# A change to a kernel

A Trainium2 kernel in raw Bass. Each change is traced through the code before it is run; then its result is given, and at the end why.

## The inputs

From the reference program:

~~~python
kernel_name = 'mk_xattn_seq_d1_seqx_r8_61e8bb'
~~~

The reference program's inputs, by name, type and shape:

~~~text
x: float32 [8, 256, 256]
ctx_2048: float32 [8, 1601, 256]
mask_BxS2_bf1: bool [8, 1601]
L0_xattn_ln1_w: float32 [256]
L0_xattn_ln1_b: float32 [256]
L0_xattn_q_w: float32 [256, 256]
L0_xattn_q_b: float32 [256]
L0_xattn_k_w: float32 [256, 256]
L0_xattn_k_b: float32 [256]
L0_xattn_v_w: float32 [256, 256]
L0_xattn_v_b: float32 [256]
L0_xattn_cproj_w: float32 [256, 256]
L0_xattn_cproj_b: float32 [256]
L0_xattn_ln2_w: float32 [256]
L0_xattn_ln2_b: float32 [256]
L0_xattn_fc_w: float32 [256, 1024]
L0_xattn_fc_b: float32 [1024]
L0_xattn_proj_w: float32 [1024, 256]
L0_xattn_proj_b: float32 [256]
~~~

## The kernel

This version passes the check below. Parts that the changes do not touch are left out, as marked.

~~~python
from contextlib import ExitStack
import numpy as np
import concourse.bass as bass
from concourse import mybir
F32 = mybir.dt.float32
F32R = mybir.dt.float32r
BF16 = mybir.dt.bfloat16
U8 = mybir.dt.uint8
I32 = mybir.dt.int32
ALU = mybir.AluOpType
ACT = mybir.ActivationFunctionType
AX = mybir.AxisListType
P = 128
B, LQ, LK, D = 8, 256, 1601, 256
H, HD = 16, 16
INNER = 4 * D
KC = D // P
TOK = B * LQ // P
QT = LQ // P
KT = -(-LK // P)
KP = KT * P
TAIL = LK - (KT - 1) * P
HG = 4
SLOTS = H // HG
HM = P // HD
VW = HD + 1
NT = [3, 3, 3, 4]
CH = len(NT)
T0 = [sum(NT[:c]) for c in range(CH)]
NK = [min(LK, (T0[c] + NT[c]) * P) - T0[c] * P for c in range(CH)]
NKE = [n + n % 2 for n in NK]
NKM = max(NKE)
CHUNK = [c for c in range(CH) for _ in range(NT[c])]
HALF = P // 2
NJ = HG // 2
MASKROW, MAXROW = 3 * HD, 3 * HD + 1
# ... lines 37 to 42 left out
NTG = B * LQ // TG
TT = TG // P
NI = INNER // P
QG = HG * LQ
PBUF = 4
# ... lines 48 to 53 stand in the diff
          15: (1, 0, 0), 17: (1, 0, 1), 21: (1, 1, 0), 23: (1, 1, 1)}
ROWS_AT = {5: (0, 2), 11: (0, 3), 19: (1, 0), 25: (1, 1)}
TURN_AT = {1: SLOTS - 1, 8: 0, 14: 1, 21: 2}
ATT_AT, CPROJ_AT, XT_AT, Q_AT = 2, 3, 4, 5
XSUMS_AT = {6 + i: 2 * QT + i for i in range(TOK - 2 * QT)}
YN_AT, YT_AT = 13, 16
STRADDLE = (7, 20)
HEAD_K = [(mt, c) for mt in range(2) for c in range(CH)]
HEAD_MAX = [(s, j) for s in range(2) for j in range(NJ)]
# ... lines 63 to 88 left out
def k_use(b, mt, c):
    return HEAD_K.index((mt, c)) if b == 0 else kb_use(b - 1, pair_of(K_AT, (mt, c)))
def v_use(b, kt):
    return HEAD_X.index(f"v{kt}") if b == 0 else xb_use(b - 1, pair_of(V_AT, kt))
# ... lines 93 to 100 left out
def build(nc, x, ctx_t, mask, w_kv, w_qc, fc, pj, cols, rows, ident, out):
    stack = ExitStack()
    with stack:
        def sb(name, shape, dt, where=stack):
            return where.enter_context(nc.sbuf_tensor(name, shape, dt))
        def sem(name):
            return stack.enter_context(nc.semaphore(name))
        k_scr = nc.dram_tensor("k_scr", [B, 2, 2, P, KP], F32).ap()
        v_scr = nc.dram_tensor("v_scr", [B, P, SLOTS, KT * HG * VW], F32).ap()
# ... lines 110 to 113 left out
        O = stack.enter_context(nc.psum_tensor("O", [P, 2, 512], F32))
        MB = stack.enter_context(nc.psum_tensor("MB", [P, 512], F32))
        XB = stack.enter_context(nc.psum_tensor("XB", [P, 512], F32))
        KB = O[:, 1, :]
        idn = sb("idn", [P, P], F32)
        hid = sb("hid", [P, TOK, D], F32)
        good = sb("good", [P, QT, HG], F32)
# ... lines 121 to 124 left out
        mv = sb("mv", [P, TOK, 2], F32)
        rs = sb("rs", [P, 4, TOK], F32)
        mv1 = sb("mv1", [P, TOK, 2], F32)
        rs1 = sb("rs1", [P, 4, TOK], F32)
        cols_s = sb("cols_s", [P, 20], F32)
        rows_s = sb("rows_s", [P, 3, D], F32)
        w_qc_s = sb("w_qc_s", [P, 2, KC, D], F32)
        some = sb("some", [P, B], F32)
# ... lines 133 to 139 stand in the diff
        ones = sb("ones", [2, LQ], F32)
        some_b = sb("some_b", [B, 2], F32)
        ln1_w, ln1_b, ln2_w, ln2_b = (cols_s[:, 2 * i:2 * i + 2] for i in range(4))
# ... lines 143 to 145 left out
        kst = sb("kst", [P, SLOTS, NJ, KP], F32R, mid)
        qst = sb("qst", [P, SLOTS, NJ, LQ], F32R, mid)
        kst_d, qst_d = kst[:].bitcast(F32), qst[:].bitcast(F32)
        mid.close()
        last = ExitStack()
# ... lines 151 to 156 left out
        vsl = sb("vsl", [P, 2, SLOTS, KT, HG * VW], F32)
        pr = sb("pr", [P, PBUF, QG], F32)
        w_raw = pr[:, 0, :].rearrange("p (a k d) -> p a k d", a=2, k=KC)
        mk_u = pr[0:B, 1, :].bitcast(U8)[:, 0:LK]
        mk_f = pr[0:B, 2:4, :].rearrange("p a n -> p (a n)")[:, 0:LK]
        early = ExitStack()
        w_hi = sb("w_hi", [P, 2, KC, D], F32R, early)
        w_lo = sb("w_lo", [P, 2, KC, D], F32R, early)
# ... lines 165 to 176 stand in the diff
        fc_hi = sb("fc_hi", [P, KC, INNER], F32R, late)
        fc_lo = sb("fc_lo", [P, KC, INNER], F32R, late)
        pj_hi = sb("pj_hi", [P, NI, D], F32R, late)
        pj_lo = sb("pj_lo", [P, NI, D], F32R, late)
        y_hi = sb("y_hi", [P, 2, KC, TG], F32R, late)
        y_lo = sb("y_lo", [P, 2, KC, TG], F32R, late)
        late.close()
        yn = fc_raw[:].rearrange("p k (a d) -> p (k a) d", d=D).rearrange("p (a t) d -> p a t d", a=2)
        yT = pj_raw[:].rearrange("p (a k u) d -> p a k (u d)", a=2, k=KC)
# ... lines 186 to 192 stand in the diff
        pads_set, w_split, mask_steps = map(sem, ("pads_set", "w_split", "mask_steps"))
        hi_done, lo_done, kh_done, qh_done, ql_done = map(sem, ("hi_done", "lo_done", "kh_done", "qh_done", "ql_done"))
        ln_steps, ln_root = sem("ln_steps"), sem("ln_root")
        good_steps, good_ready, flag_done = map(sem, ("good_steps", "good_ready", "flag_done"))
        xn_done, xb_done, xagain_done = map(sem, ("xn_done", "xb_done", "xagain_done"))
        o_zeroed, again_zeroed = sem("o_zeroed"), sem("again_zeroed")
        mlpw_hi, mlpw_lo = sem("mlpw_hi"), sem("mlpw_lo")
        kb_ready, kb_taken, mb_ready, mb_taken, xb_ready, xb_taken = map(
            sem, ("kb_ready", "kb_taken", "mb_ready", "mb_taken", "xb_ready", "xb_taken"))
        ONE = 1
        def section(name):
            s = Section()
            s.slot_in = [sem(f"{name}_slot_in{i}") for i in range(SLOTS)]
            s.mrow_in = [sem(f"{name}_mrow_in{i}") for i in range(SLOTS)]
            s.scores_done = sem(f"{name}_scores_done")
            s.exp_done = sem(f"{name}_exp_done")
            s.o_ready = sem(f"{name}_o_ready")
            s.o_taken = sem(f"{name}_o_taken")
            s.rec_done = sem(f"{name}_rec_done")
            s.h_steps = sem(f"{name}_h_steps")
            s.var_done = sem(f"{name}_var_done")
            s.root_done = sem(f"{name}_root_done")
            s.rstd_steps = sem(f"{name}_rstd_steps")
            s.yn_done = sem(f"{name}_yn_done")
            s.yt_ready = sem(f"{name}_yt_ready")
            s.yt_done = sem(f"{name}_yt_done")
            s.yhi_done = sem(f"{name}_yhi_done")
            s.ylo_done = sem(f"{name}_ylo_done")
            s.fc_ready = sem(f"{name}_fc_ready")
            s.g_done = sem(f"{name}_g_done")
            s.ghi_done = sem(f"{name}_ghi_done")
            s.glo_done = sem(f"{name}_glo_done")
            s.pj_ready = sem(f"{name}_pj_ready")
            s.ob_half = sem(f"{name}_ob_half")
            s.ob_done = sem(f"{name}_ob_done")
            s.out_done = [sem(f"{name}_out_done{i}") for i in range(2)]
            return s
        first = section("first")
        whole = section("whole")
        max_ready, max_taken, mx_done, x_ready, x_taken = map(
            sem, ("max_ready", "max_taken", "mx_done", "x_ready", "x_taken"))
        USES = HG * len(ALLKEYS) + 1
        XU = SLOTS + 2
        HEAD = TOK - QT
        XA_VAR = 4 * QT + 1
        XB0 = XA_VAR + 5
        XB_VAR = XB0 + 2 * (TOK - 2 * QT) + 1
        def failed(eng):
            eng.wait_ge(flag_done, 1)
            return eng.If(eng.value_load(flag[0:1, 0:1], min_val=0, max_val=1) < 1)
        block = stack.enter_context(nc.Block())
# ... lines 244 to 252 stand in the diff
                              ).then_inc(s_.slot_in[s], 16)
                eng.dma_start(kst_d[r0 + MASKROW:r0 + MASKROW + 1, s, :, 0:LK],
                              mask_scr[bass.ds(b, 1), :].unsqueeze(1).broadcast_to([1, NJ, LK])
                              ).then_inc(s_.slot_in[s], 16)
                for r, copies in ((0, 2), (1, 1)):
                    eng.dma_start(qst_d[r0 + 2 * HD * r:r0 + 2 * HD * r + copies * HD, s, :, :].rearrange("p j q -> p (j q)"),
                                  q_scr[bass.ds(b, 1), s // 2, r].rearrange("o (d h) q -> o d (h q)", h=HM)[
                                      :, :, h0 * LQ:(h0 + NJ) * LQ].broadcast_to([copies, HD, NJ * LQ])
# ... lines 261 to 276 stand in the diff
                    sp.dma_start(q_scr[b, mt].rearrange("r p q -> p r q"), qpart[:, mt, :, :].bitcast(F32)
                                 ).then_inc(q_out, 16)
            def send_rows(s_, b, s):
                for g_ in range(2):
                    r = g_ * HALF + MAXROW
                    sp.dma_start(qst_d[r:r + 1, s, :, :], mrow[NJ * g_:NJ * g_ + NJ, s % 2, :].bitcast(F32)
                                 ).then_inc(s_.mrow_in[s], 16)
# ... lines 284 to 302 stand in the diff
            load_ctx(sp, 0, 1)
            load_ctx(sp, 0, 2)
            sp.dma_start(w_qc_s[:], w_qc).then_inc(wqc_in, 16)
            load_ctx(sp, 0, 3)
            sp.dma_start(hid[:, 2 * QT:TOK, :], x[2 * QT:TOK].rearrange("n p d -> p n d")).then_inc(xrest_in, 16)
            sp.wait_ge(mask_steps, 4)
            sp.dma_start(some_scr.rearrange("o b -> b o"), some_b[:, 1:2]).then_inc(some_out, 16)
            sp.dma_start(mask_scr, mk_f).then_inc(mask_out, 16)
# ... lines 311 to 342 stand in the diff
                first_rows(b, 2)
# ... lines 344 to 371 stand in the diff
                    sp.wait_ge(s_.ob_done, t + 1)
                    sp.dma_start(out[t * P:(t + 1) * P, :], ob[:, t % 2, :]).then_inc(s_.out_done[t % 2], 16)
# ... lines 374 to 383 stand in the diff
                    for s in range(SLOTS):
                        fill(sp, whole, b, s)
                        sp.dma_start(vsl[:, 0, s, :, :].rearrange("p t w -> p (t w)"),
                                     v_scr[bass.ds(b, 1), :, s, :].rearrange("o p w -> (o p) w")).then_inc(whole.slot_in[s], 16)
                    for s in range(SLOTS):
                        sp.wait_ge(max_taken, ONE + USES * (SLOTS * b + s + 1))
                        send_rows(whole, b, s)
                store_out(whole)
        @block.gpsimd
        def _(pool):
            nc.gpsimd.memset(ones[:], 1.0).then_inc(pads_set, 1)
            pool.wait_ge(pads_set, 1)
            nc.gpsimd.memset(ones[0:1, :], -MASKED).then_inc(pads_set, 1)
# ... lines 397 to 403 stand in the diff
                nc.gpsimd.memset(vsl[64:TAIL, par, :, KT - 1, :], 1.0).then_inc(pads_set, 1)
                pool.wait_ge(pads_set, before + 3)
            def c_high(b, c):
# ... lines 407 to 409 left out
            def c_low(b, c):
                pool.wait_ge(hi_done, CH * b + c + 1)
                n = NKE[c]
                nc.gpsimd.tensor_tensor(c_lo[:, c, :, 0:n], cT[:, c, :, 0:n], c_hi[:, c, :, 0:n].bitcast(F32),
                                        ALU.subtract).then_inc(lo_done, 1)
            def x_bias(b):
                pool.wait_ge(xn_done, b + 1)
# ... lines 417 to 427 stand in the diff
                for c in range(CH):
                    pool.wait_ge(kb_ready, k_use(b - 1, 1, c) + 1)
                    pool.wait_ge(xb_ready, v_use(b - 1, T0[c] + NT[c] - 1) + 1)
                    c_high(b, c)
                    c_low(b, c)
                x_bias(b)
            pool.wait_ge(mlpw_in, 32)
            nc.gpsimd.tensor_copy(fc_hi[:], fc_raw[:]).then_inc(mlpw_hi, 1)
            nc.gpsimd.tensor_copy(pj_hi[:], pj_raw[:]).then_inc(mlpw_hi, 1)
            pool.wait_ge(mlpw_hi, 2)
            nc.gpsimd.tensor_tensor(fc_lo[:], fc_raw[:], fc_hi[:].bitcast(F32), ALU.subtract).then_inc(mlpw_lo, 1)
            nc.gpsimd.tensor_tensor(pj_lo[:], pj_raw[:], pj_hi[:].bitcast(F32), ALU.subtract).then_inc(mlpw_lo, 1)
            def y_low(s_):
                for c in range(NTG):
                    pool.wait_ge(s_.yhi_done, c + 1)
                    if c >= 2:
                        pool.wait_ge(s_.fc_ready, NI * (c - 1))
                    nc.gpsimd.tensor_tensor(y_lo[:, c % 2], yT[:, c % 2], y_hi[:, c % 2].bitcast(F32),
# ... lines 446 to 451 stand in the diff
                y_low(whole)
        @block.scalar
        def _(act):
            act.dma_start(mk_u, mask).then_inc(mask_in, 16)
            act.dma_start(cols_s[:], cols).then_inc(cols_in, 16)
            act.dma_start(rows_s[:], rows.partition_broadcast(P)).then_inc(rows_in, 16)
            act.dma_start(idn[:], ident).then_inc(idn_in, 16)
            def high(c):
                act.wait_ge(ctx_in[c], 16)
                nc.scalar.activation(c_hi[:, c, :, 0:NKE[c]], cT[:, c, :, 0:NKE[c]], ACT.Copy).then_inc(hi_done, 1)
            def x_root(t0, t1, steps):
                act.wait_ge(ln_steps, steps)
                nc.scalar.activation(rs1[:, 1, t0:t1], rs1[:, 0, t0:t1], ACT.Sqrt).then_inc(ln_root, 1)
# ... lines 465 to 467 left out
            def exponential(s_, b, n):
                act.wait_ge(s_.scores_done, STEPS * b + n + 1)
                nc.scalar.activation(pr[:, n % PBUF, :], S[:, 2 * (n % 2):2 * (n % 2) + 2, :]
                                     .rearrange("p a n -> p (a n)"), ACT.Exp).then_inc(s_.exp_done, 1)
            def y_t(s_, c):
                for k in range(KC):
                    act.wait_ge(s_.yt_ready, KC * c + k + 1)
# ... lines 475 to 478 left out
            def gelus(s_):
                for c in range(NTG):
                    for i in range(NI):
# ... lines 482 to 485 left out
                        nc.scalar.activation(g[:, j % 2, :], S[:, j % 4, :], ACT.Gelu_apprx_tanh,
                                             bias=fcb_s[:, i:i + 1]).then_inc(s_.g_done, 1)
                        if i == 6 and c + 1 < NTG:
# ... lines 489 to 502 stand in the diff
                        h_root(first, 0, 0, HEAD)
                    if b == B - 1 and n == 2 * YT_AT + 4:
                        act.wait_ge(mlpw_lo, 2)
# ... lines 506 to 516 left out
        def _(dve):
            for s_ in (first, whole):
                dve.sem_inc(s_.h_steps, ONE)
            dve.sem_inc(max_taken, ONE)
            dve.sem_inc(x_taken, ONE)
            dve.sem_inc(whole.o_taken, ONE)
            dve.wait_ge(wkv_in, 16)
            nc.vector.tensor_copy(w_hi[:], w_raw).then_inc(w_split, 1)
# ... lines 525 to 532 stand in the diff
                nc.vector.tensor_scalar(mk_f, mk_f, some_b[:, 0:1], MASKED, ALU.subtract, ALU.mult).then_inc(mask_steps, 1)
                nc.vector.tensor_scalar(some_b[:, 1:2], some_b[:, 0:1], SCALE, None, ALU.mult).then_inc(mask_steps, 1)
            def newton(rs_, steps, before, root, roots):
                dve.wait_ge(root, roots)
                nc.vector.reciprocal(rs_[2], rs_[1]).then_inc(steps, 1)
                dve.wait_ge(steps, before + 1)
                nc.vector.tensor_tensor(rs_[3], rs_[0], rs_[2], ALU.mult).then_inc(steps, 1)
                dve.wait_ge(steps, before + 2)
                nc.vector.tensor_tensor(rs_[3], rs_[3], rs_[2], ALU.mult).then_inc(steps, 1)
                dve.wait_ge(steps, before + 3)
                nc.vector.tensor_scalar(rs_[3], rs_[3], -0.5, 1.5, ALU.mult, ALU.add).then_inc(steps, 1)
                dve.wait_ge(steps, before + 4)
                nc.vector.tensor_tensor(rs_[2], rs_[2], rs_[3], ALU.mult).then_inc(steps, 1)
                dve.wait_ge(steps, before + 5)
            def x_stats(n):
                nc.vector.bn_stats(st[:, n, :], hid[:, n, :]).then_inc(ln_steps, 1)
            def x_moments(t0, t1, steps):
                dve.wait_ge(ln_steps, steps)
                for n in range(t0, t1):
                    nc.vector.bn_aggr(mv1[:, n, :], st[:, n, :]).then_inc(ln_steps, 1)
                dve.wait_ge(ln_steps, steps + t1 - t0)
                nc.vector.tensor_scalar(rs1[:, 0, t0:t1], mv1[:, t0:t1, 1], EPS, None, ALU.add).then_inc(ln_steps, 1)
            def x_normalise(b):
                for q in range(QT):
                    n = QT * b + q
                    last = nc.vector.tensor_scalar(xn[:, q, :], hid[:, n, :], mv1[:, n, 0:1], rs1[:, 2, n:n + 1],
                                                   ALU.subtract, ALU.mult)
# ... lines 560 to 568 stand in the diff
                dve.wait_ge(kh_done, u + 1)
                nc.vector.scalar_tensor_tensor(out=kpart[:, i, 1, 0:n], in0=KB[:, 0:n], scalar=bk_s[:, mt:mt + 1],
                                               in1=kpart[:, i, 0, 0:n].bitcast(F32), op0=ALU.add, op1=ALU.subtract
                                               ).then_inc(kb_taken, 1)
            def v_evac(b, kt):
                m = TAIL if kt == KT - 1 else P
                if kt == 0:
                    dve.wait_ge(pads_set, 7 if b == 0 else 10)
                    if b >= 2:
                        dve.wait_ge(v_out, 16 * (b - 1))
                dve.wait_ge(xb_ready, v_use(b, kt) + 1)
                nc.vector.tensor_tensor(
                    vsl[0:m, b % 2, :, kt, :].rearrange("p s (h w) -> p s h w", w=VW)[:, :, :, 0:HD],
                    XB[0:m, 0:D].rearrange("p (s h d) -> p s h d", s=SLOTS, d=HD),
                    bv_s[0:m, :].rearrange("p (s h d) -> p s h d", s=SLOTS, d=HD), ALU.add).then_inc(xb_taken, 1)
            def xt_evac(use):
                dve.wait_ge(xb_ready, use + 1)
# ... lines 586 to 588 left out
                last.then_inc(xb_taken, 1)
            def q_evac(b, use):
                dve.wait_ge(some_in, 16)
                dve.wait_ge(xb_ready, use + 1)
# ... lines 593 to 595 left out
                last.then_inc(xb_taken, 1)
                if b > 0:
                    dve.wait_ge(q_out, 32 * b)
                dve.wait_ge(xb_taken, use + 1)
                nc.vector.tensor_copy(qpart[:, :, 0, :], qf[:]).then_inc(qh_done, 1)
# ... lines 601 to 603 left out
            def max_evac(s, j, kb, mb):
# ... lines 605 to 608 left out
                nc.vector.tensor_reduce(mx[:, s % 2, :, NJ + j], KB.rearrange("p (q k) -> p q k", q=QT), AX.X, ALU.max,
                                        negate=True).then_inc(kb_taken, 1)
            def rows_evac(b, s, mb):
                if b > 0 or s >= 2:
                    dve.wait_ge(first.mrow_in[(s + 2) % SLOTS], 32 * (b if s < 2 else b + 1))
                dve.wait_ge(mb_ready, mb + 1)
# ... lines 615 to 621 stand in the diff
                if s_ is first:
                    dve.wait_ge(good_steps, n + 1)
                    nc.vector.scalar_tensor_tensor(out=good[:], in0=ot[:, :, :, HD], scalar=LARGE, in1=good[:],
                                                   op0=ALU.is_lt, op1=ALU.mult).then_inc(good_steps, 1)
                dve.wait_ge(s_.rec_done, n + 1)
                return nc.vector.tensor_tensor(
                    att[:, :, s * HG * HD:(s + 1) * HG * HD].rearrange("p q (h d) -> p q h d", d=HD),
                    ot[:, :, :, 0:HD], rec[:].unsqueeze(3).broadcast_to([P, QT, HG, HD]), ALU.mult)
            def divide(b, s, use):
                dve.wait_ge(xb_ready, use + 1)
                quotient(first, SLOTS * b + s, s).then_inc(xb_taken, 1)
            def att_evac(use):
                dve.wait_ge(xb_ready, use + 1)
                nc.vector.tensor_copy(attT[:].rearrange("p k q -> p (k q)"), XB[:, :]).then_inc(xb_taken, 1)
# ... lines 636 to 640 left out
            def hidden(b, use):
                rows_ = slice(QT * b, QT * b + QT)
                dve.wait_ge(xb_done, b + 1)
                dve.wait_ge(xb_ready, use + 1)
                nc.vector.tensor_tensor(hid[:, rows_, :], XB[:, :].rearrange("p (q d) -> p q d", q=QT), hid[:, rows_, :],
                                        ALU.add).then_inc(xb_taken, 1)
                dve.wait_ge(xb_taken, use + 1)
                h_stats(first, b)
            def moments(s_, t0, t1, before):
                for n in range(t0, t1):
                    nc.vector.bn_aggr(mv[:, n, :], st[:, n, :]).then_inc(s_.rstd_steps, 1)
                dve.wait_ge(s_.rstd_steps, before + t1 - t0)
                nc.vector.tensor_scalar(rs[:, 0, t0:t1], mv[:, t0:t1, 1], EPS, None, ALU.add).then_inc(s_.var_done, 1)
            def rs_rows(r, t0, t1):
                return [r[:, i, t0:t1] for i in range(4)]
            def normalise(s_, t):
                if t >= 2:
                    dve.wait_ge(s_.yt_ready, KC * (t - 1))
# ... lines 659 to 662 left out
            def y_high(s_, c):
                dve.wait_ge(s_.yt_done, KC * (c + 1))
# ... lines 665 to 679 left out
            def checked():
                dve.wait_ge(good_steps, SLOTS * B + 1)
                nc.vector.tensor_reduce(good_p[:], good[:], AX.XY, ALU.min).then_inc(good_steps, 1)
                dve.wait_ge(good_ready, 1)
                nc.vector.tensor_reduce(good_all[:], MB[0:1, 0:P], AX.X, ALU.min).then_inc(good_steps, 1)
                dve.wait_ge(good_steps, SLOTS * B + 3)
                nc.vector.tensor_copy(flag[:], good_all[:]).then_inc(flag_done, 1)
            def mlp(s_):
                for c in range(NTG):
# ... lines 689 to 705 left out
                    for t in range(TT):
                        n = TT * c + t
                        dve.wait_ge(s_.pj_ready, n + 1)
                        if n >= 2:
                            dve.wait_ge(s_.out_done[n % 2], 16 * (n // 2))
                        nc.vector.tensor_tensor(ob[:, n % 2, :], O[:, n % 2, 0:D], pjb_s, ALU.add).then_inc(s_.ob_half, 1)
# ... lines 712 to 736 stand in the diff
            for c in range(CH):
                k_evac(0, 1, c)
                head(3 + c)
            head(7)
            max_evac(0, 0, len(HEAD_K), 0)
            head(8)
            max_evac(0, 1, len(HEAD_K) + 1, 1)
            head(9)
# ... lines 745 to 751 left out
            def units(b, p):
# ... lines 753 to 805 left out
            def all_maxima(n, s):
# ... lines 807 to 814 left out
                nc.vector.tensor_copy(mrow[:, s % 2, :], MB[0:HG, 0:LQ]).then_inc(max_taken, 1)
            with failed(dve):
                nc.vector.memset(O[:, 0, 0:LQ], 0.0).then_inc(again_zeroed, 1)
                dve.wait_ge(xagain_done, 1)
                with dve.Fori(0, B) as b:
                    for s in range(SLOTS):
# ... lines 821 to 827 stand in the diff
                    nc.vector.tensor_copy(attT[:].rearrange("p k q -> p (k q)"), XB[:, :]).then_inc(x_taken, 1)
                    dve.wait_ge(x_ready, XU * b + SLOTS + 2)
                    rows_ = bass.ds(QT * b, QT)
                    nc.vector.tensor_tensor(hid[:, rows_, :], XB[:, :].rearrange("p (q d) -> p q d", q=QT), hid[:, rows_, :],
                                            ALU.add).then_inc(x_taken, 1)
                    dve.wait_ge(x_taken, ONE + XU * (b + 1))
                    h_stats(whole, b)
                dve.wait_ge(whole.h_steps, ONE + B)
# ... lines 836 to 841 left out
        def _(pe):
# ... lines 843 to 850 left out
            def k_unit(b, mt, c):
                n, cut = NKE[c], slice(mt * P, (mt + 1) * P)
                if mt == 0:
                    pe.wait_ge(lo_done, CH * b + c + 1)
                bank_free(kb_taken, k_use(b, mt, c))
                product3(KB[:, 0:n], [(w_hi[:, 0, k, cut], w_lo[:, 0, k, cut]) for k in range(KC)],
                         [(c_hi[:, c, k, 0:n], c_lo[:, c, k, 0:n]) for k in range(KC)]).then_inc(kb_ready, 1)
            def v_unit(b, kt):
                c, m = CHUNK[kt], TAIL if kt == KT - 1 else P
                cut = slice((kt - T0[c]) * P, (kt - T0[c]) * P + m)
                pe.wait_ge(lo_done, CH * b + c + 1)
                bank_free(xb_taken, v_use(b, kt))
                product3(XB[0:m, 0:D], [(c_hi[:, c, k, cut], c_lo[:, c, k, cut]) for k in range(KC)],
                         [(w_hi[:, 1, k, :], w_lo[:, 1, k, :]) for k in range(KC)]).then_inc(xb_ready, 1)
# ... lines 865 to 914 left out
            def scores(b, n):
                s, kt = divmod(n, KT)
                if kt == 0:
                    pe.wait_ge(first.mrow_in[s], 32 * (b + 1))
                if STEPS * b + n >= 2:
                    pe.wait_ge(first.exp_done, STEPS * b + n - 1)
                score_products(s, kt, n).then_inc(first.scores_done, 1)
            def values(b, n):
                s, kt = divmod(n, KT)
                if n == 0:
                    pe.wait_ge(xb_taken, v_use(b, KT - 1) + 1)
                if kt == 0 and SLOTS * b + s > 0:
                    pe.wait_ge(first.o_taken, SLOTS * b + s)
                pe.wait_ge(first.exp_done, STEPS * b + n + 1)
                last = value_products(b % 2, s, kt, n)
                if kt == KT - 1:
# ... lines 931 to 937 stand in the diff
                    for q in range(QT):
                        last = nc.tensor.transpose(XB[:, k * LQ + q * P:k * LQ + (q + 1) * P],
                                                   att[:, q, k * P:(k + 1) * P], idn[:])
                return last
            def cproj_products():
                for q in range(QT):
                    for k in range(KC):
                        last = nc.tensor.matmul(XB[:, q * D:(q + 1) * D], attT[:, k, q * P:(q + 1) * P],
                                                w_qc_s[:, 1, k, :], start=k == 0, stop=k == KC - 1)
                return last
            def turn_o(b, s, use):
                pe.wait_ge(first.o_taken, SLOTS * b + s + 1)
# ... lines 950 to 957 left out
            def turn_y(s_, t):
                for i in range(TT):
                    pe.wait_ge(s_.yn_done, TT * t + i + 1)
                    for k in range(KC):
                        if t >= 1 and i == 0:
                            pe.wait_ge(s_.yt_done, KC * (t - 1) + k + 1)
# ... lines 964 to 967 left out
            def ending(i):
# ... lines 969 to 976 left out
                elif i == 4:
                    pe.wait_ge(xb_taken, XB_END + 3)
            def mlp(s_):
                for c in range(NTG):
                    pe.wait_ge(s_.ylo_done, c + 1)
                    for i in range(NI):
# ... lines 983 to 986 left out
                        product3(S[:, j % 4, :], [(fc_hi[:, k, cut], fc_lo[:, k, cut]) for k in range(KC)],
                                 [(y_hi[:, c % 2, k, :], y_lo[:, c % 2, k, :]) for k in range(KC)]).then_inc(s_.fc_ready, 1)
# ... lines 989 to 992 left out
                        if s_ is first and c == 1 and i == 7:
                            pe.wait_ge(first.yt_done, KC * (c + 2))
                            pe.wait_ge(good_steps, SLOTS * B + 2)
                            nc.tensor.matmul(MB[0:1, 0:P], good_p[:], idn[:], start=True, stop=True).then_inc(good_ready, 1)
                    for t in range(TT):
                        n = TT * c + t
                        if s_ is first and n < 2:
                            pe.wait_ge(first.o_taken, SLOTS * B)
# ... lines 1001 to 1010 left out
                        last.then_inc(s_.pj_ready, 1)
            pe.sem_inc(whole.exp_done, ONE)
# ... lines 1013 to 1039 left out
            pe.wait_ge(o_zeroed, 1)
            def units(b, p):
# ... lines 1042 to 1046 left out
                if p in TURN_AT and (b > 0 or p > 1):
                    if b == B - 1 and p > YT_AT:
                        pe.wait_ge(first.yt_done, KC)
# ... lines 1050 to 1063 left out
                if b == B - 1 and p == YT_AT:
                    pe.wait_ge(mb_taken, MB_END)
                    pe.wait_ge(xb_taken, xb_use(b, p))
                    turn_y(first, 0)
            for b in range(B):
                for p in range(PAIRS):
                    for n in (2 * p, 2 * p + 1):
                        scores(b, n)
                    before = [(b, n - 2) if n >= 2 else (b - 1, STEPS + n - 2) for n in (2 * p, 2 * p + 1)]
# ... lines 1073 to 1083 left out
            def all_maxima(n, b, s):
                pe.wait_ge(whole.slot_in[s], 16 * (FILLS + 1) * (b + 1))
                for h in range(HG):
                    g_, j = h // NJ, h % NJ
# ... lines 1088 to 1095 left out
            with failed(pe):
                pe.wait_ge(again_zeroed, 1)
                with pe.Fori(0, B) as b:
                    for s in range(SLOTS):
                        all_maxima(SLOTS * b + s, b, s)
                        pe.wait_ge(whole.mrow_in[s], ONE + 32 * (b + 1))
                        for kt in range(KT):
                            n = KT * s + kt
                            pe.wait_ge(whole.exp_done, STEPS * b + n + ONE)
                            score_products(s, kt, n).then_inc(whole.scores_done, 1)
                            pe.wait_ge(whole.exp_done, STEPS * b + n + 1 + ONE)
# ... lines 1107 to 1152 left out
~~~

## The check

Each version is built for the chip and then run in the instruction-level simulator with its race detector on. The run must end, and the outputs must be finite and agree with the reference within bounds. A version can fail by a data race, a semaphore race, a deadlock, NaN or inf, wrong values, a read of memory that it has not written, or a refusal by the build. The simulator fills memory that was never written with NaN and refuses most reads of bytes that still belong to an earlier tile.

## Change 1, to the kernel above

~~~diff
--- before.py
+++ after.py
@@ -48,6 +48,8 @@
 STEPS = SLOTS * KT
 PAIRS = STEPS // 2
 SAMPLE = 256
+KBUF = 4
+CTX_AT = [24, 28, 32, 36]
 K_AT = {0: (0, 0), 2: (0, 1), 4: (0, 2), 6: (0, 3), 8: (1, 0), 10: (1, 1), 12: (1, 2), 14: (1, 3)}
 V_AT = {0: 0, 6: 1, 7: 2, 9: 3, 10: 4, 11: 5, 12: 6, 13: 7, 15: 8, 16: 9, 17: 10, 18: 11, 19: 12}
 MAX_AT = {1: (0, 2, 0), 3: (0, 2, 1), 7: (0, 3, 0), 9: (0, 3, 1),
@@ -133,7 +135,7 @@
         mx = sb("mx", [P, 2, QT, HG], F32)
         mxp = sb("mxp", [P, QT, HG, 4], F32)
         mrow = sb("mrow", [HG, 2, LQ], F32R)
-        osb = sb("osb", [P, 2, LQ], F32)
+        osb = sb("osb", [P, LQ], F32)
         rec = sb("rec", [P, QT, HG], F32)
         att = sb("att", [P, QT, D], F32)
         attT = sb("attT", [P, KC, LQ], F32)
@@ -165,12 +167,11 @@
         c_hi = sb("c_hi", [P, CH, KC, NKM], F32R, early)
         cT = sb("cT", [P, CH, KC, NKM], F32, early)
         c_lo = sb("c_lo", [P, CH, KC, NKM], F32R, early)
-        kpart = sb("kpart", [P, 2, 2, NKM], F32R, early)
-        qf = sb("qf", [P, 2, LQ], F32, early)
+        kpart = sb("kpart", [P, KBUF, 2, NKM], F32R, early)
         qpart = sb("qpart", [P, 2, 2, LQ], F32R, early)
         xn = sb("xn", [P, QT, D], F32, early)
-        xT = sb("xT", [P, KC, LQ], F32, early)
         early.close()
+        qf, xT = xn, attT
         late = ExitStack()
         fc_raw = sb("fc_raw", [P, KC, INNER], F32, late)
         pj_raw = sb("pj_raw", [P, NI, D], F32, late)
@@ -186,7 +187,7 @@
         cols_in, rows_in, wkv_in, wqc_in, idn_in, x_in, xrest_in, mask_in = map(
             sem, ("cols_in", "rows_in", "wkv_in", "wqc_in", "idn_in", "x_in", "xrest_in", "mask_in"))
         ctx_in = [sem(f"ctx_in{c}") for c in range(CH)]
-        k_out = [sem(f"k_out{i}") for i in range(2)]
+        k_out = [sem(f"k_out{i}") for i in range(KBUF)]
         v_out, q_out = sem("v_out"), sem("q_out")
         mask_out, some_out, some_in, ones_in, mlpw_in, xagain_in = map(
             sem, ("mask_out", "some_out", "some_in", "ones_in", "mlpw_in", "xagain_in"))
@@ -244,9 +245,9 @@
         def load_ctx(eng, b, c):
             eng.dma_start(cT[:, c, :, 0:NK[c]], ctx_t[b, :, :, T0[c] * P:T0[c] * P + NK[c]].rearrange("k p t -> p k t")
                           ).then_inc(ctx_in[c], 16)
-        def fill(eng, s_, b, s):
+        def fill(eng, s_, b, s, halves=range(2)):
             rows_of = k_scr[bass.ds(b, 1), s // 2].rearrange("o r (d h) t -> (o r d) h t", h=HM)
-            for g_ in range(2):
+            for g_ in halves:
                 r0, h0 = g_ * HALF, HG * (s % 2) + NJ * g_
                 eng.dma_start(kst_d[r0:r0 + 2 * HD, s, :, 0:LK], rows_of[:, h0:h0 + NJ, 0:LK]).then_inc(s_.slot_in[s], 16)
                 eng.dma_start(kst_d[r0 + 2 * HD:r0 + 3 * HD, s, :, 0:LK], rows_of[0:HD, h0:h0 + NJ, 0:LK]
@@ -261,16 +262,25 @@
                                   ).then_inc(s_.slot_in[s], 16)
         FILLS = 10
         def k_landed(eng, units):
-            eng.wait_ge(k_out[0], 16 * ((units + 1) // 2))
-            eng.wait_ge(k_out[1], 16 * (units // 2))
+            for i in range(KBUF):
+                eng.wait_ge(k_out[i], 16 * ((units + KBUF - 1 - i) // KBUF))
         UK = 2 * CH
+        def first_fill(eng, b, s, halves=range(2)):
+            eng.wait_ge(q_out, 32 * (b + 1))
+            k_landed(eng, UK * b + CH * (s // 2 + 1))
+            if b == 0:
+                eng.wait_ge(mask_out, 16)
+                eng.wait_ge(ones_in, 16 * 6)
+            else:
+                eng.wait_ge(first.scores_done, STEPS * (b - 1) + KT * (s + 1))
+            fill(eng, first, b, s, halves)
         @block.sync
         def _(sp):
             def store_k(b, mt, c):
                 u, t, n = UK * b + CH * mt + c, T0[c] * P, NK[c]
                 sp.wait_ge(kb_taken, k_use(b, mt, c) + 1)
                 sp.dma_start(k_scr[b, mt, :, :, t:t + n].rearrange("r p t -> p r t"),
-                             kpart[:, u % 2, :, 0:n].bitcast(F32)).then_inc(k_out[u % 2], 16)
+                             kpart[:, u % KBUF, :, 0:n].bitcast(F32)).then_inc(k_out[u % KBUF], 16)
             def store_q(b):
                 sp.wait_ge(ql_done, b + 1)
                 for mt in range(2):
@@ -284,19 +294,14 @@
             def first_rows(b, s):
                 sp.wait_ge(mb_taken, rows_use(b, s) + 1)
                 send_rows(first, b, s)
-            def first_fill(b, s):
-                sp.wait_ge(q_out, 32 * (b + 1))
-                k_landed(sp, UK * b + CH * (s // 2 + 1))
-                if b > 0:
-                    sp.wait_ge(first.scores_done, STEPS * (b - 1) + KT * (s + 1))
-                fill(sp, first, b, s)
-            def next_ctx(b, c):
-                if b < B:
-                    sp.wait_ge(lo_done, CH * (b - 1) + c + 1)
-                    load_ctx(sp, b, c)
-            def store_v(b):
-                sp.wait_ge(xb_taken, v_use(b, KT - 1) + 1)
-                sp.dma_start(v_scr[b], vsl[:, b % 2].rearrange("p s t w -> p s (t w)")).then_inc(v_out, 16)
+            def constant_rows():
+                for r0 in (0, HALF):
+                    sp.dma_start(kst_d[r0 + MASKROW:r0 + MASKROW + 1, :, :, LK:KP].rearrange("p s j t -> p (s j) t"),
+                                 ones[0:1, 0:KP - LK].unsqueeze(1).broadcast_to([1, SLOTS * NJ, KP - LK])).then_inc(ones_in, 16)
+                    sp.dma_start(kst_d[r0 + MAXROW:r0 + MAXROW + 1, :, :, :].rearrange("p s j (n t) -> p (s j n) t", t=P),
+                                 ones[1:2, 0:P].unsqueeze(1).broadcast_to([1, SLOTS * NJ * KT, P])).then_inc(ones_in, 16)
+                    sp.dma_start(qst_d[r0 + MASKROW:r0 + MASKROW + 1, :, :, :].rearrange("p s j t -> p (s j) t"),
+                                 ones[1:2, 0:LQ].unsqueeze(1).broadcast_to([1, SLOTS * NJ, LQ])).then_inc(ones_in, 16)
             sp.dma_start(w_raw, w_kv).then_inc(wkv_in, 16)
             load_ctx(sp, 0, 0)
             sp.dma_start(hid[:, 0:2 * QT, :], x[0:2 * QT].rearrange("n p d -> p n d")).then_inc(x_in, 16)
@@ -311,32 +316,17 @@
             sp.wait_ge(some_out, 16)
             sp.dma_start(some[:], some_scr[0].partition_broadcast(P)).then_inc(some_in, 16)
             sp.wait_ge(pads_set, 3)
-            for r0 in (0, HALF):
-                sp.dma_start(kst_d[r0 + MASKROW:r0 + MASKROW + 1, :, :, LK:KP].rearrange("p s j t -> p (s j) t"),
-                             ones[0:1, 0:KP - LK].unsqueeze(1).broadcast_to([1, SLOTS * NJ, KP - LK])).then_inc(ones_in, 16)
-                sp.dma_start(kst_d[r0 + MAXROW:r0 + MAXROW + 1, :, :, :].rearrange("p s j (n t) -> p (s j n) t", t=P),
-                             ones[1:2, 0:P].unsqueeze(1).broadcast_to([1, SLOTS * NJ * KT, P])).then_inc(ones_in, 16)
-                sp.dma_start(qst_d[r0 + MASKROW:r0 + MASKROW + 1, :, :, :].rearrange("p s j t -> p (s j) t"),
-                             ones[1:2, 0:LQ].unsqueeze(1).broadcast_to([1, SLOTS * NJ, LQ])).then_inc(ones_in, 16)
+            constant_rows()
             for c in range(CH):
                 store_k(0, 0, c)
             store_q(0)
-            sp.wait_ge(mask_out, 16)
-            sp.wait_ge(ones_in, 16 * 6)
-            first_fill(0, 0)
-            first_fill(0, 1)
+            first_fill(sp, 0, 0, [0])
             for c in range(CH):
                 store_k(0, 1, c)
-            first_fill(0, 2)
-            next_ctx(1, 0)
-            next_ctx(1, 1)
             first_rows(0, 0)
-            next_ctx(1, 2)
             first_rows(0, 1)
-            next_ctx(1, 3)
-            store_v(0)
             for b in range(B):
-                first_fill(b, 3)
+                first_fill(sp, b, 3)
                 if b + 1 < B:
                     for c in range(3):
                         store_k(b + 1, 0, c)
@@ -344,28 +334,16 @@
                 if b + 1 < B:
                     store_q(b + 1)
                     store_k(b + 1, 0, 3)
-                    first_fill(b + 1, 0)
+                    first_fill(sp, b + 1, 0)
                     store_k(b + 1, 1, 0)
-                    next_ctx(b + 2, 0)
                     store_k(b + 1, 1, 1)
-                    next_ctx(b + 2, 1)
                 first_rows(b, 3)
                 if b + 1 < B:
                     store_k(b + 1, 1, 2)
-                    first_fill(b + 1, 1)
+                    first_fill(sp, b + 1, 1)
                     store_k(b + 1, 1, 3)
-                    next_ctx(b + 2, 2)
                     first_rows(b + 1, 0)
-                    next_ctx(b + 2, 3)
-                    first_fill(b + 1, 2)
-                    store_v(b + 1)
-                if b + 2 == B:
-                    k_landed(sp, UK * B)
-                    sp.wait_ge(q_out, 32 * B)
-                    sp.wait_ge(xb_taken, v_use(B - 1, KT - 1) + 1)
-                    sp.dma_start(fc_raw[:], fc).then_inc(mlpw_in, 16)
-                    sp.dma_start(pj_raw[:], pj).then_inc(mlpw_in, 16)
-                if b + 1 < B:
+                    first_fill(sp, b + 1, 2)
                     first_rows(b + 1, 1)
             def store_out(s_):
                 for t in range(TOK):
@@ -374,10 +352,13 @@
                 for i in range(2):
                     sp.wait_ge(s_.out_done[i], 16 * TOK // 2)
             store_out(first)
+            sp.wait_ge(v_out, 16 * B)
             with failed(sp):
                 for s in range(SLOTS):
                     sp.sem_inc(whole.mrow_in[s], ONE)
-                sp.wait_ge(v_out, 16 * B)
+                sp.wait_ge(pads_set, 11)
+                constant_rows()
+                sp.wait_ge(ones_in, 16 * 12)
                 sp.dma_start(hid[:], x.rearrange("n p d -> p n d")).then_inc(xagain_in, 16)
                 with sp.Fori(0, B) as b:
                     sp.wait_ge(whole.h_steps, ONE + b)
@@ -397,7 +378,8 @@
             nc.gpsimd.memset(kst_d[:, :, :, LK:KP], 0.0).then_inc(pads_set, 1)
             nc.gpsimd.memset(cT[:, CH - 1, :, NK[-1]:NKM], 0.0).then_inc(pads_set, 1)
             def v_pads(par, before):
-                nc.gpsimd.memset(vsl[:, par], 1.0).then_inc(pads_set, 1)
+                pool.wait_ge(pads_set, before)
+                nc.gpsimd.memset(vsl[:, par].rearrange("p s t (h w) -> p (s t h) w", w=VW)[:, :, HD], 1.0).then_inc(pads_set, 1)
                 pool.wait_ge(pads_set, before + 1)
                 nc.gpsimd.memset(vsl[64:P, par, :, KT - 1, :], 0.0).then_inc(pads_set, 1)
                 pool.wait_ge(pads_set, before + 2)
@@ -417,11 +399,10 @@
                 rows_ = slice(QT * b, QT * b + QT)
                 nc.gpsimd.tensor_tensor(hid[:, rows_, :], hid[:, rows_, :], bc_s.unsqueeze(1).broadcast_to([P, QT, D]),
                                         ALU.add).then_inc(xb_done, 1)
-            c_low(0, 0)
             v_pads(0, 4)
-            for c in range(1, CH):
+            v_pads(1, 7)
+            for c in range(CH):
                 c_low(0, c)
-            v_pads(1, 7)
             pool.wait_ge(rows_in, 16)
             x_bias(0)
             for b in range(1, B):
@@ -446,6 +427,8 @@
                                             ALU.subtract).then_inc(s_.ylo_done, 1)
             y_low(first)
             with failed(pool):
+                pool.wait_ge(first.pj_ready, TOK)
+                nc.gpsimd.memset(kst_d[:, :, :, LK:KP], 0.0).then_inc(pads_set, 1)
                 pool.wait_ge(xagain_in, 16)
                 nc.gpsimd.tensor_tensor(hid[:], hid[:], bc_s.unsqueeze(1).broadcast_to([P, TOK, D]), ALU.add
                                         ).then_inc(xagain_done, 1)
@@ -489,14 +472,42 @@
                             y_t(s_, c + 1)
                     if c == 0 and s_ is first:
                         h_root(first, 1, HEAD, TOK)
+            def next_ctx(b, c):
+                act.wait_ge(lo_done, CH * (b - 1) + c + 1)
+                load_ctx(act, b, c)
+            def store_v(b):
+                act.wait_ge(xb_taken, v_use(b, KT - 1) + 1)
+                act.dma_start(v_scr[b], vsl[:, b % 2].rearrange("p s t w -> p s (t w)")).then_inc(v_out, 16)
+            def load_mlp():
+                k_landed(act, UK * B)
+                act.wait_ge(q_out, 32 * B)
+                act.wait_ge(xb_taken, v_use(B - 1, KT - 1) + 1)
+                act.dma_start(fc_raw[:], fc).then_inc(mlpw_in, 16)
+                act.dma_start(pj_raw[:], pj).then_inc(mlpw_in, 16)
             act.wait_ge(cols_in, 16)
             act.wait_ge(pads_set, 4)
+            act.wait_ge(mask_in, 16)
+            nc.scalar.activation(mk_f, mk_u, ACT.Copy).then_inc(mask_steps, 1)
             high(0)
+            high(1)
             x_root(0, 2 * QT, XA_VAR)
-            for c in range(1, CH):
+            for c in range(2, CH):
                 high(c)
+            for c in range(CH):
+                next_ctx(1, c)
+            first_fill(act, 0, 0, [1])
+            first_fill(act, 0, 1)
+            first_fill(act, 0, 2)
             for b in range(B):
                 for n in range(STEPS):
+                    if n == 10 and b == 0:
+                        store_v(0)
+                    if n in CTX_AT and b + 2 < B:
+                        next_ctx(b + 2, CTX_AT.index(n))
+                    if n == 48 and b + 1 < B:
+                        store_v(b + 1)
+                    if n == 44 and b + 2 == B:
+                        load_mlp()
                     if b == 0 and n == 40:
                         x_root(2 * QT, TOK, XB_VAR)
                     if b == B - 1 and n == 20:
@@ -525,8 +536,6 @@
             dve.wait_ge(w_split, 1)
             nc.vector.tensor_tensor(w_lo[:], w_raw, w_hi[:].bitcast(F32), ALU.subtract).then_inc(w_split, 1)
             def mask_rows():
-                dve.wait_ge(mask_in, 16)
-                nc.vector.tensor_copy(mk_f, mk_u).then_inc(mask_steps, 1)
                 dve.wait_ge(mask_steps, 1)
                 nc.vector.tensor_reduce(some_b[:, 0:1], mk_f, AX.X, ALU.max).then_inc(mask_steps, 1)
                 dve.wait_ge(mask_steps, 2)
@@ -560,9 +569,9 @@
                 last.then_inc(xn_done, 1)
             def k_evac(b, mt, c):
                 u, n = UK * b + CH * mt + c, NK[c]
-                i, use = u % 2, k_use(b, mt, c)
-                if u >= 2:
-                    dve.wait_ge(k_out[i], 16 * (u // 2))
+                i, use = u % KBUF, k_use(b, mt, c)
+                if u >= KBUF:
+                    dve.wait_ge(k_out[i], 16 * (u // KBUF))
                 dve.wait_ge(kb_ready, use + 1)
                 nc.vector.tensor_scalar(kpart[:, i, 0, 0:n], KB[:, 0:n], bk_s[:, mt:mt + 1], None, ALU.add
                                         ).then_inc(kh_done, 1)
@@ -615,7 +624,7 @@
                 nc.vector.tensor_copy(mrow[:, s % 2, :], MB[0:HG, 0:LQ]).then_inc(mb_taken, 1)
             def take_o(b, s):
                 dve.wait_ge(first.o_ready, SLOTS * b + s + 1)
-                nc.vector.tensor_copy(osb[:, s % 2, :], O[:, 0, 0:LQ]).then_inc(first.o_taken, 1)
+                nc.vector.tensor_copy(osb[:], O[:, 0, 0:LQ]).then_inc(first.o_taken, 1)
             def quotient(s_, n, s):
                 ot = XB[:, 0:QT * P].rearrange("p (q h w) -> p q h w", q=QT, w=32)
                 nc.vector.reciprocal(rec[:], ot[:, :, :, HD]).then_inc(s_.rec_done, 1)
@@ -712,25 +721,25 @@
                         dve.wait_ge(s_.ob_half, n + 1)
                         nc.vector.tensor_tensor(ob[:, n % 2, :], ob[:, n % 2, :], hid[:, n, :], ALU.add
                                                 ).then_inc(s_.ob_done, 1)
+            def head(kt):
+                v_evac(0, kt)
+            mask_rows()
+            nc.vector.memset(good[:], 1.0).then_inc(good_steps, 1)
+            nc.vector.memset(O[:, 0, 0:LQ], 0.0).then_inc(o_zeroed, 1)
             dve.wait_ge(x_in, 16)
             for n in range(2 * QT):
                 x_stats(n)
             x_moments(0, 2 * QT, 2 * QT)
-            nc.vector.memset(good[:], 1.0).then_inc(good_steps, 1)
-            nc.vector.memset(O[:, 0, 0:LQ], 0.0).then_inc(o_zeroed, 1)
             dve.wait_ge(cols_in, 16)
             dve.wait_ge(rows_in, 16)
-            newton(rs_rows(rs1, 0, 2 * QT), ln_steps, XA_VAR, ln_root, 1)
-            x_normalise(0)
-            mask_rows()
-            def head(kt):
-                v_evac(0, kt)
             k_evac(0, 0, 0)
             head(0)
             k_evac(0, 0, 1)
             head(1)
+            newton(rs_rows(rs1, 0, 2 * QT), ln_steps, XA_VAR, ln_root, 1)
             k_evac(0, 0, 2)
             head(2)
+            x_normalise(0)
             k_evac(0, 0, 3)
             xt_evac(HEAD_X.index("xt"))
             q_evac(0, HEAD_X.index("q"))
@@ -821,7 +830,7 @@
                         n = SLOTS * b + s
                         all_maxima(n, s)
                         dve.wait_ge(whole.o_ready, n + 1)
-                        nc.vector.tensor_copy(osb[:, s % 2, :], O[:, 0, 0:LQ]).then_inc(whole.o_taken, 1)
+                        nc.vector.tensor_copy(osb[:], O[:, 0, 0:LQ]).then_inc(whole.o_taken, 1)
                         dve.wait_ge(x_ready, XU * b + s + 1)
                         quotient(whole, n, s).then_inc(x_taken, 1)
                     dve.wait_ge(x_ready, XU * b + SLOTS + 1)
@@ -931,7 +940,7 @@
                     last.then_inc(first.o_ready, 1)
             def turn_products(s):
                 for q in range(QT):
-                    last = nc.tensor.transpose(XB[:, q * P:(q + 1) * P], osb[:, s % 2, q * P:(q + 1) * P], idn[:])
+                    last = nc.tensor.transpose(XB[:, q * P:(q + 1) * P], osb[:, q * P:(q + 1) * P], idn[:])
                 return last
             def att_products():
                 for k in range(KC):
~~~

### Trace

1. The diff, hunk by hunk.
- Constants `KBUF = 4` and `CTX_AT`.
- `osb` goes from two halves to one.
- `kpart` gets 4 buffers; `qf, xT = xn, attT` alias older tensors.
- `k_out` becomes four semaphores; `fill` takes `halves`; `k_landed` is rewritten.
- `first_fill` takes an engine and carries the mask and ones waits for b = 0.
- `store_k` indexes by `u % KBUF`.
- SP gets `constant_rows` and loses ctx loads, V stores, MLP loads and part of the first fills. The `v_out` wait leaves the `failed` block.
- Pool: the first memset of `v_pads` writes only the ones column; `v_pads(1, 7)` moves ahead of `c_low`; the retry adds a `kst` memset.
- ACT takes the mask cast, the moved DMAs and some fills.
- DVE: `mask_rows` comes first, while `newton` and `x_normalise` come later; `k_evac` uses four buffers.
- `take_o`, the retry copy and the PE transposes use the single `osb`.

2. Space, bytes per partition. Early: `w_hi`+`w_lo` 8192, `c_hi`/`cT`/`c_lo` 3×14400 = 43200, `kpart` 4·2·450·4 = 14400, `qpart` 4096, `xn` 2048; total 71936. With TG = 512, inferred from `S[:, j % 4, :]`, late is 65536, so early decides.
`kst` 53248, `qst` 8192, `vsl` 28288, `pr` 16384, `hid` 16384 bring 194432. The visible small tensors, with `st` taken as 384, add about 17.4 KB, giving about 211.9 KB. The Trainium skill's SBUF page puts usable space near 208 KiB, 212992. The net change is +7200 −4096 −1024 = +2080. About 1 KB remains, but the overlay tensors at lines 151-156 are left out, so an exact total cannot be formed. The printed sizes fit.

3. Does the four-way `kpart` count correctly? u = 0..3 do not wait. u = 4 waits `k_out[0]` ≥ 16; u = 63 waits `k_out[3]` ≥ 16·15, the stores u = 3..59. Store u+4 cannot issue before `k_evac(u+4)`, which waited for store u, so one DMA per semaphore is in flight.
`k_landed(4)` asks 16·(7//4, 6//4, 5//4, 4//4) = 16 each; `k_landed(8)` asks 32 each; 64 units ask 256 each. Counts agree.

4. Does `qf = xn` clobber a live reader? Both are [P, 2, 256]. PE reads `xn` for the xt transposes; `xt_evac` waits their `xb_ready`, and `q_evac` follows on DVE and its use, so PE is done with `xn`. The copy to `qpart` waits `xb_taken, use + 1`. Lines 601-603 are left out, but no printed Pool or ACT line reads `qf`. The next `x_normalise` is later on DVE, behind `k_evac`'s wait on `kh_done`, which a DVE instruction issued after the reads of `qf` increments; that wait closes this.

5. Does `xT = attT` collide? In batch b, att goes to pair 2, cproj 3, xt 4, q 5. `hidden` waits for the cproj product before adding, so PE has read `attT` before `xt_evac` writes it. `q_evac` waits for the q product before the next att write at pair 2 of b+1. The head's xt and q come before any att. Ordered.

6. Single `osb`: slot 0 ends at n = 12, its values come at n = 14 (pair 7), and its turn is at pair 8; the next slot ends at n = 25, values at n = 27 (pair 13). `divide` waits for the transposes through `xb_ready` and precedes the next `take_o`. Slot 3 carries to pair 1 of the next batch, far before pair 7. In the retry, `x_ready` waits follow each copy. Closed.

7. `v_pads`: pads counts are 1, 2 for `ones`, 3 `kst`, 4 `cT`, then 5-7 and 8-10. Are the D cells written? `v_evac` writes columns 0..15 for all 128 rows of kt 0..11, and rows 0..64 at kt 12 (TAIL = 65). Rows 65..127 at kt 12 are zeroed; row 64 gets ones, then data. Column 16 gets ones everywhere and is corrected on the tail. `v_evac` waits 7 or 10. No hole for PE or `store_v`.

8. Head order. ACT needs `pads_set` 4 and `mask_in`, casts u8 into `mk_f` (count 1), and DVE raises `mask_steps` to 4. ACT does `high(0)` and `high(1)` before `x_root`, which waits `ln_steps` 9 = 4 stats + 4 aggregates + 1. DVE reaches 9 before `k_evac(0, 0, 0)`; that evac needs only chunk 0. `newton` needs `ln_root` 1, with nothing later on DVE behind it; `k_evac(0, 0, 2)` needs `high(2)`, after the root. xt follows v2 on XB, and `x_normalise(0)` precedes `xt_evac`. No cycle.

9. Split first fill: slot 0 gets five DMAs from SP and five from ACT, 160 in all, which PE needs in full. Both engines wait `q_out`, K units, `mask_out` and `ones_in` 96. ACT's slot 2 fill needs units 4..7, stored by SP with no ACT dependency after its half fill. `mask_out` also protects `mk_f` before exponentials overwrite `pr`.

10. Moved loads. `next_ctx(1, c)` waits `lo_done` c+1, so the `cT` readers are done. At b = 0, n = 24, `next_ctx(2, 0)` waits 5, from `c_low(1, 0)`, which needs head products only. At b = 5 the last one loads ctx 7. `store_v(b + 1)` at n = 48 follows V pair 19 (n = 38). As to `v_out`: could store b−1 fill a wait meant for b−2? Both were on the SP queue and are now on the ACT queue, with the same wait on `xb_taken` and the same thresholds, so the change likely adds no new overlap.

11. `load_mlp` at b = 6, n = 44 waits all 64 K units, `q_out` 256 and the last V evacuation. K(7, 1, 3) is computed at pair 14 and stored after `scores_done` of 26 steps; V by n = 38. Exponentials 0..43 are already issued, so PE gets that far. Those waits cover `w_hi`, `w_lo`, `c_*` and `kpart` under the late overlay.

12. Retry: the Pool memset makes `pads_set` 11, SP waits 11, reissues six rows, and waits 192. Whether `ob` lies under the `kst` pads is in lines left out, and the branch runs only if `flag` is 0.

13. Forecast: no fault is met in the printed lines. The riskiest access is `qf` written over `xn`, closed by the `xb_ready` wait in `xt_evac`. Residual doubt lies in the thin SBUF margin and the unseen overlay lines.

Verdict before the run: it passes the check (chance of passing: 77 in 100).

### Result

The version passed the check. It also gave the right result on a Trainium2 chip.

## Why change 1 passed

A near version failed with a semaphore race:

~~~text
SemaphoreRace: The program ends on core 0 but no engine of the core is ordered after these semaphore increments. Wait for each on core 0 before the program ends (a plain Pool drain also waits for Pool's own DMAs):
  semaphore $116 v_out: Activation (I-2214) (incremented it to 128)
~~~

From that version to this one (the hunks that bear on the fault; 3 others are left out):

~~~diff
--- before.py
+++ after.py
@@ -351,8 +353,11 @@
                     sp.wait_ge(s_.out_done[i], 16 * TOK // 2)
             store_out(first)
+            sp.wait_ge(v_out, 16 * B)
             with failed(sp):
                 for s in range(SLOTS):
                     sp.sem_inc(whole.mrow_in[s], ONE)
-                sp.wait_ge(v_out, 16 * B)
+                sp.wait_ge(pads_set, 11)
+                constant_rows()
+                sp.wait_ge(ones_in, 16 * 12)
                 sp.dma_start(hid[:], x.rearrange("n p d -> p n d")).then_inc(xagain_in, 16)
                 with sp.Fori(0, B) as b:
~~~

The easiest place to break was the end of the program. Change 1 moves `store_v` to the Activation queue, so someone must be ordered after its last increment of `v_out`. Eight stores raise it to 16·8 = 128. `v_evac` waits only for `16 * (b - 1)`, at most 96, so it never covers the last two stores.

The near version kept `sp.wait_ge(v_out, 16 * B)` inside `with failed(sp):`. When the flag is good that body is skipped, and nothing waits for 128. The message names exactly this: `v_out`, Activation, incremented to 128. Its rule is that some engine must be ordered after each such DMA increment before the program ends; the rule comes from the message. This version puts the wait after `store_out(first)`, on every path.

The guarded wait also stands in the starting kernel, which passed. There SP issued both `store_v` and the later output stores and waited for `out_done`. Likely that ordered it: the Trainium skill's DMA page says a semaphore write lands after all earlier writes from that SDMA engine, and both transfers span 128 partitions. On Activation no awaited DMA follows the last store, since `load_mlp` comes earlier, at n = 44.

The rebuilt constant rows and the Pool memset serve the retry; the message does not concern them.

The trace in hindsight. The forecast was right. The deciding fact was nevertheless not traced: step 1 records "The `v_out` wait leaves the `failed` block", but step 10 treats `v_out` only between batches, and no step asks who waits for 128 at the end. Step 10 also closes by comparison with the passing code. The recounts hold: 71936 early bytes, 2080 bytes of growth, thresholds 240 and 256 on `k_out`, 160 per slot, 192 on `ones_in`. Steps 2, 4 and 12 rested partly on left-out lines. The pass settles the space doubt of step 2; whether the retry branch ran is not shown, so step 12 stays open.

To carry over. When a DMA moves to another engine's queue, check that its last increment is awaited on every path to the program's end, since a wait inside a conditional body covers only the path that enters it.
